# A change to a kernel

A Trainium2 kernel in Tile. Each change is traced through the code before it is run; then its result is given, and at the end why.

## The inputs

From the reference program:

~~~python
kernel_name = 'mk_macaron_d1_jaxref_r4_d3e0fe'
_drawn_inputs = setup_inputs
def setup_inputs(seed: int=0):
    np.random.seed(seed)
    _w = jnp.asarray
    def _L0_attn_setup():
        import jax, jax.numpy as jnp
        import numpy as np
        B_SZ, T, D_IN, H = (8, 256, 256, 256)
        key = jax.random.key(seed)
        ks = jax.random.split(key, 9)
        lim_u = 1.0 / np.sqrt(D_IN)
        return {'x': jax.random.normal(ks[0], (B_SZ, T, D_IN), dtype=jnp.float32), 'W_u': jax.random.uniform(ks[1], (H, D_IN), jnp.float32, -lim_u, lim_u), 'b_u': jax.random.uniform(ks[2], (H,), jnp.float32, -lim_u, lim_u), 'W_g': jax.random.uniform(ks[3], (H, D_IN), jnp.float32, -lim_u, lim_u), 'b_g': jax.random.uniform(ks[4], (H,), jnp.float32, -lim_u, lim_u), 'A': jnp.eye(H, dtype=jnp.float32) * 0.6, 'Bm': jax.random.normal(ks[5], (H, H), dtype=jnp.float32), 'Cm': jax.random.normal(ks[6], (H, H), dtype=jnp.float32), 'D': jax.random.normal(ks[7], (H,), dtype=jnp.float32)}
    _L0_attn_in = _L0_attn_setup()
    def _L0_ffn_setup():
        import math
        import jax, jax.numpy as jnp
        from jax import lax
        import numpy as np
        E = 16
        K = 2
        CF = 1.25
        key = jax.random.key(seed)
        k0, k1, k2, k3, k4 = jax.random.split(key, 5)
        B, S, D, H = (2, 512, 256, 256)
        scale = 0.02
        return {'x': jax.random.normal(k0, (B, S, D), dtype=jnp.float32), 'router_w': jax.random.normal(k1, (D, E), dtype=jnp.float32) * scale, 'gate_w': jax.random.normal(k2, (E, D, H), dtype=jnp.float32) * scale, 'up_w': jax.random.normal(k3, (E, D, H), dtype=jnp.float32) * scale, 'down_w': jax.random.normal(k4, (E, H, D), dtype=jnp.float32) * scale}
    _L0_ffn_in = _L0_ffn_setup()
    _d = {'L0_attn_x': _L0_attn_in['x'], 'L0_attn_W_u': _L0_attn_in['W_u'], 'L0_attn_b_u': _L0_attn_in['b_u'], 'L0_attn_W_g': _L0_attn_in['W_g'], 'L0_attn_b_g': _L0_attn_in['b_g'], 'L0_attn_A': _L0_attn_in['A'], 'L0_attn_Bm': _L0_attn_in['Bm'], 'L0_attn_Cm': _L0_attn_in['Cm'], 'L0_attn_D': _L0_attn_in['D'], 'L0_ffn_router_w': _L0_ffn_in['router_w'], 'L0_ffn_gate_w': _L0_ffn_in['gate_w'], 'L0_ffn_up_w': _L0_ffn_in['up_w'], 'L0_ffn_down_w': _L0_ffn_in['down_w']}
    _x0 = _d['L0_attn_x']
    _d['L0_attn_x'] = jax.random.normal(jax.random.fold_in(jax.random.key(seed), 1), (4, 2048, 256), dtype=_x0.dtype)
    del _x0
    return _d
def setup_inputs(seed=0):
    import zlib
    import numpy as np
    out = dict(_drawn_inputs(seed))
    spreads = {}
    factors = {'L0_attn_b_g': 3.414,
     'L0_attn_D': 3.651,
     'L0_ffn_router_w': 8.0,
     'L0_ffn_gate_w': 8.0,
     'L0_ffn_up_w': 8.0,
     'L0_ffn_down_w': 8.0}
    for name, (base, spread) in spreads.items():
        noise = np.random.default_rng([zlib.crc32(name.encode()), seed]).standard_normal(out[name].shape)
        drawn = base * np.exp(spread * noise) if base else spread * noise
        out[name] = jnp.asarray(drawn.astype(out[name].dtype))
    for name, factor in factors.items():
        out[name] = (out[name] * factor).astype(out[name].dtype)
    return out
~~~

## The kernel

This version passes the check below.

~~~python
from contextlib import ExitStack, nullcontext
import concourse.bass as bass
import concourse.tile as tile
from concourse import mybir
from concourse._compat import with_exitstack
from concourse.masks import make_identity, make_upper_triangular
F32 = mybir.dt.float32
I32 = mybir.dt.int32
AF = mybir.ActivationFunctionType
ALU = mybir.AluOpType
AX = mybir.AxisListType
PSUM = bass.MemoryType.PSUM
DRAM = bass.MemoryType.DRAM
P = 128
D = 256
KC = D // P
E = 16
K = 2
NTOK = 8192
GT = 8
NG = NTOK // (GT * P)
NT = NTOK // P
CAPACITY = 1280
REGION = NTOK + P
NB = (NTOK * K + E * (P - 1)) // P
PER_GROUP = GT * K
LAST = NB - (PER_GROUP * NG - (E - 1))
EPS = 1e-5
AHEAD = 5
C_TOK, C_EXP, C_W = D, D + 1, D + 3
ROW = D + 8
BATCH = 4
T = NTOK // BATCH
L = 32
NC = T // L
NS = BATCH * NC
SUB = 512
def over_last(ap, n):
    return ap.unsqueeze(len(ap.shape)).to_broadcast([*ap.shape, n])
def over_first(ap, n):
    return ap.unsqueeze(1).to_broadcast([ap.shape[0], n, *ap.shape[1:]])
def window(g):
    first = max(0, PER_GROUP * g - (E - 1))
    return first, (NB if g == NG else PER_GROUP * (g + 1) - (E - 1))
def only_after(tc, group, ins, after):
    for a in after:
        tc.add_manual_dep(
            ins,
            a.name,
            mybir.DependencyInfo(mybir.DependencyClass.Sync, mybir.DependencyReason.DATA),
            reason="rows in common",
        )
    tc.declare_no_dep(ins, group=group, keep=list(after), reason="no rows in common")
    tc.add_to_no_dep_group(group, ins)
@with_exitstack
def macaron_kernel(ctx: ExitStack, tc: tile.TileContext, t: dict, out: bass.AP):
    nc = tc.nc
    const = ctx.enter_context(tc.tile_pool(name="const", bufs=1))
    dram = ctx.enter_context(tc.tile_pool(name="dram", bufs=1, space=DRAM))
    def by_group(rows):
        return rows.rearrange("(g j p) d -> g p j d", j=GT, p=P)
    x_in = by_group(t["x"].flatten_outer_dims())
    out_v = by_group(out.flatten_outer_dims())
    ident = const.tile([P, P], F32, name="ident")
    make_identity(nc, ident)
    before = const.tile([P, P], F32, name="before")
    make_upper_triangular(nc, before, val=1.0, diag=False)
    ones = const.tile([P, P], F32, name="ones")
    nc.vector.memset(ones, 1.0)
    rev = const.tile([P, E], F32, name="rev")
    padio = const.tile([P, E], F32, name="padio")
    blk = const.tile([P, NB + 1], F32, name="blk")
    spare = const.tile([P, 1], F32, name="spare")
    dummy = const.tile([P, 1], I32, name="dummy")
    tri = const.tile([P, E, E], F32, name="tri")
    nc.gpsimd.iota(dummy, pattern=[[0, 1]], base=E * REGION, channel_multiplier=1)
    tok = const.tile([P, NT], F32, name="tok")
    with tc.tile_pool(name="count", bufs=1) as cp:
        for dst, step, base, by_p in (
            (rev, -1, E, 0),
            (padio, REGION, 0, 1),
            (blk, 1, 0, 0),
            (spare, 0, K * NTOK, 1),
            (tok, K * P, 0, K),
        ):
            i = cp.tile(list(dst.shape), I32, name="i")
            nc.gpsimd.iota(i, pattern=[[step, dst.shape[1]]], base=base, channel_multiplier=by_p)
            nc.vector.tensor_copy(dst, i)
        up = cp.tile([P, E], F32, name="up")
        nc.vector.tensor_scalar(up, rev, -1.0, float(E), ALU.mult, ALU.add)
        nc.vector.tensor_tensor(tri, over_first(up, E), over_last(up, E), ALU.is_le)
    pad = const.tile([P, ROW], F32, name="pad")
    nc.vector.memset(pad, 0.0)
    nc.vector.memset(pad[:, C_EXP : C_EXP + K], -1.0)
    nc.vector.tensor_copy(pad[:, C_TOK : C_TOK + 1], spare)
    rw = const.tile([P, KC, E], F32, name="rw")
    nc.scalar.dma_start(rw, t["router_w"].rearrange("(k p) e -> p k e", p=P))
    def load_experts(pool):
        w_gu = pool.tile([P, E, KC, 2, D], F32, name="w_gu")
        w_dn = pool.tile([P, E, KC, D], F32, name="w_dn")
        for e in range(0, E, 4):
            s = slice(e, e + 4)
            for n, w in enumerate(("gate_w", "up_w")):
                nc.sync.dma_start(
                    w_gu[:, s, :, n, :].rearrange("p e k h -> p (e k) h"),
                    t[w][s].rearrange("e (k p) h -> p (e k) h", p=P),
                )
            nc.sync.dma_start(
                w_dn[:, s].rearrange("p e k h -> p (e k) h"),
                t["down_w"][s].rearrange("e (k p) h -> p (e k) h", p=P),
            )
        return w_gu, w_dn
    in_order = {mybir.EngineType.PE, mybir.EngineType.Activation, mybir.EngineType.DVE}
    def tile_stats(pool, mv, xt, j):
        st = pool.tile([P, nc.vector.BN_STATS_DIM], F32, name="st")
        nc.vector.bn_stats(st, xt[:, j, :])
        nc.vector.bn_aggr(mv[:, j, :], st)
    def norm_stats(pool, xt):
        mv = pool.tile([P, GT, 2], F32, name="mv")
        for j in range(GT):
            tile_stats(pool, mv, xt, j)
        return mv, norm_scale(pool, mv)
    def norm_scale(pool, mv):
        ve = pool.tile([P, GT], F32, name="ve")
        nc.vector.tensor_scalar_add(ve, mv[:, :, 1], EPS)
        r = pool.tile([P, GT], F32, name="r")
        ri = r.bitcast(I32)
        nc.vector.tensor_single_scalar(ri, ve.bitcast(I32), 1, ALU.logical_shift_right)
        nc.vector.tensor_scalar(ri, ri, -1.0, float(0x5F3759DF), ALU.mult, ALU.add)
        for _ in range(3):
            q = pool.tile([P, GT], F32, name="q")
            nc.vector.scalar_tensor_tensor(q, r, -0.5, r, ALU.mult, ALU.mult)
            nc.vector.tensor_tensor(q, q, ve, ALU.mult)
            rn = pool.tile([P, GT], F32, name="rn")
            nc.vector.scalar_tensor_tensor(rn, q, 1.5, r, ALU.add, ALU.mult)
            r = rn
        return r
    def normalize(dst, src, mv, r, j):
        nc.vector.tensor_scalar(dst, src, mv[:, j, 0:1], r[:, j : j + 1], ALU.subtract, ALU.mult)
    class Half:
        def __init__(self, f):
            self.f = f
            self.x_disp = dram.tile([E * REGION + P, ROW], F32, name=f"x_disp{f}")
            self.puts = []
            self.scatters = [[] for _ in range(NG + 1)]
            self.y_disp = dram.tile([K * NTOK + LAST * P, D], F32, name=f"y_disp{f}")
            self.whole, self.front, self.back = ExitStack(), ExitStack(), ExitStack()
            self.one = self.whole.enter_context(tc.tile_pool(name=f"fone{f}", bufs=1))
            enter = self.front.enter_context
            self.sm = enter(tc.tile_pool(name=f"fsm{f}", bufs=2))
            self.xn = enter(tc.tile_pool(name=f"fxn{f}", bufs=2))
            self.xt = enter(tc.tile_pool(name=f"fxt{f}", bufs=3))
            self.ps_t = enter(tc.tile_pool(name=f"fpt{f}", bufs=1 if f == 1 else 2, space=PSUM))
            self.ps_r = enter(tc.tile_pool(name=f"fpr{f}", bufs=1, space=PSUM))
            self.ps = self.xep = self.wp = None
            self.fe = self.one.tile([P, NB + 1], F32, name="fe")
            self.fr = self.one.tile([P, NB + 1], F32, name="fr")
            nc.vector.memset(self.fe, 0.0)
            nc.vector.memset(self.fr, 0.0)
            self.full = self.one.tile([P, E], F32, name="full0")
            nc.vector.memset(self.full, 0.0)
            self.cum = None
            self.n = None
            self.b = 0
            self.loads, self.maps = [], []
            self.xes, self.xts, self.wts, self.hs, self.hts, self.es = {}, {}, {}, {}, {}, {}
            self.scatter(dummy, pad, 0)
        def scatter(self, idx, src, g):
            i = nc.gpsimd.indirect_dma_start(
                out=self.x_disp[:, :],
                out_offset=bass.IndirectOffsetOnAxis(ap=idx, axis=0),
                in_=src,
                in_offset=None,
            ).ins
            only_after(tc, f"rows{self.f}", i, [])
            self.scatters[g].append(i)
        def group(self, g, xt):
            sm = self.sm
            mv = sm.tile([P, GT, 2], F32, name="mv")
            for j in range(GT):
                tile_stats(sm, mv, xt, j)
                if j % 2:
                    yield
            r = norm_scale(sm, mv)
            xn = self.xn.tile([P, GT, ROW], F32, name="xn")
            lg = self.ps_r.tile([P, GT, E], F32, name="lg")
            nc.vector.memset(xn[:, :, C_W + K :], 0.0)
            nc.vector.tensor_copy(xn[:, :, C_TOK], tok[:, g * GT : (g + 1) * GT])
            yield
            xj = {}
            for i in range(GT + 2):
                if i < GT:
                    normalize(xn[:, i, 0:D], xt[:, i, :], mv, r, i)
                if 1 <= i <= GT:
                    j = i - 1
                    pt = self.ps_t.tile([P, KC, P], F32, name="pt")
                    for k in range(KC):
                        nc.tensor.transpose(pt[:, k, :], xn[:, j, k * P : (k + 1) * P], ident)
                    xj[j] = self.xt.tile([P, KC, P], F32, name="xt")
                    nc.scalar.copy(xj[j], pt)
                if i >= 2:
                    j = i - 2
                    for k in range(KC):
                        nc.tensor.matmul(
                            lg[:, j, :],
                            lhsT=xj[j][:, k, :],
                            rhs=rw[:, k, :],
                            start=k == 0,
                            stop=k == KC - 1,
                        )
                yield
            top = sm.tile([P, GT, K], F32, name="top")
            sel = sm.tile([P, GT, K], F32, name="sel")
            oh = sm.tile([P, GT, K, E], F32, name="oh")
            rest = lg
            for k in range(K):
                nc.vector.tensor_reduce(top[:, :, k], rest, AX.X, ALU.max)
                eq = sm.tile([P, GT, E], F32, name="eq")
                nc.vector.tensor_tensor(eq, rest, over_last(top[:, :, k], E), ALU.is_equal)
                nc.vector.tensor_tensor(eq, eq, over_first(rev, GT), ALU.mult)
                nc.vector.tensor_reduce(sel[:, :, k], eq, AX.X, ALU.max)
                nc.vector.tensor_tensor(
                    oh[:, :, k, :], over_first(rev, GT), over_last(sel[:, :, k], E), ALU.is_equal
                )
                if k < K - 1:
                    rest = sm.tile([P, GT, E], F32, name="rest")
                    nc.vector.scalar_tensor_tensor(
                        rest, oh[:, :, k, :], -1e30, lg, ALU.mult, ALU.add
                    )
                yield
            p = sm.tile([P, GT, E], F32, name="p")
            nc.vector.tensor_tensor(p, lg, over_last(top[:, :, 0], E), ALU.subtract)
            nc.scalar.activation(p, p, AF.Exp)
            rs = sm.tile([P, GT], F32, name="rs")
            nc.vector.tensor_reduce(rs, p, AX.X, ALU.add)
            nc.vector.reciprocal(rs, rs)
            pk = sm.tile([P, GT, K], F32, name="pk")
            nc.vector.tensor_tensor(pk, top, over_last(top[:, :, 0], K), ALU.subtract)
            nc.scalar.activation(pk, pk, AF.Exp)
            nc.vector.scalar_tensor_tensor(pk, pk, 0.5, over_last(rs, K), ALU.mult, ALU.mult)
            yield
            cum = sm.tile([P, GT + 1, K * E], F32, name="cum")
            if g == 0:
                nc.vector.memset(cum[:, 0, :], 0.0)
            else:
                nc.vector.tensor_copy(cum[:, 0, :], self.cum[:, GT, :])
            ohf = oh.rearrange("p j k e -> p j (k e)")
            for j in range(GT):
                nc.vector.tensor_tensor(cum[:, j + 1, :], cum[:, j, :], ohf[:, j, :], ALU.add)
            self.cum = cum
            yield
            pr = self.ps_r.tile([P, GT, K, E], F32, name="pr")
            prf = pr.rearrange("p j k e -> p (j k e)")
            nc.tensor.matmul(
                prf, lhsT=before, rhs=ohf.rearrange("p j s -> p (j s)"), start=True, stop=False
            )
            nc.tensor.matmul(
                prf,
                lhsT=ones,
                rhs=cum[:, 0:GT, :].rearrange("p j s -> p (j s)"),
                start=False,
                stop=True,
            )
            yield
            rk = sm.tile([P, GT, K, E], F32, name="rk")
            nc.scalar.copy(rk, pr)
            both = sm.tile([P, GT, E], F32, name="both")
            nc.vector.tensor_tensor(both, rk[:, :, 0, :], rk[:, :, 1, :], ALU.add)
            m = sm.tile([P, GT, K, E], F32, name="m")
            for k in range(K):
                nc.vector.tensor_tensor(m[:, :, k, :], oh[:, :, k, :], both, ALU.mult)
            yield
            pos = sm.tile([P, GT, K], F32, name="pos")
            nc.vector.tensor_reduce(pos, m, AX.X, ALU.add)
            nc.vector.tensor_tensor(rk, rk, oh, ALU.mult)
            mine = sm.tile([P, GT, K], F32, name="mine")
            nc.vector.tensor_reduce(mine, rk, AX.X, ALU.add)
            nc.vector.scalar_tensor_tensor(
                xn[:, :, C_W : C_W + K], mine, float(CAPACITY), pk, ALU.is_lt, ALU.mult
            )
            nc.vector.tensor_scalar(
                xn[:, :, C_EXP : C_EXP + K], sel, -1.0, float(E), ALU.mult, ALU.add
            )
            rowf = sm.tile([P, GT, K], F32, name="rowf")
            nc.vector.scalar_tensor_tensor(rowf, sel, -float(REGION), pos, ALU.mult, ALU.add)
            row = sm.tile([P, GT, K], I32, name="row")
            nc.vector.tensor_scalar_add(row, rowf, float(E * REGION))
            for j in range(GT):
                for k in range(K):
                    self.scatter(row[:, j, k : k + 1], xn[:, j, :], g)
                yield
            tot = self.ps_r.tile([P, K * E], F32, name="pr")
            nc.tensor.matmul(tot, lhsT=ones, rhs=cum[:, GT, :], start=True, stop=True)
            yield
            cnt = sm.tile([P, K, E], F32, name="cnt")
            nc.scalar.copy(cnt.rearrange("p k e -> p (k e)"), tot)
            n = sm.tile([P, E], F32, name="n")
            nc.vector.tensor_tensor(n, cnt[:, 0, :], cnt[:, 1, :], ALU.add)
            self.n = n
            ni = sm.tile([P, E], I32, name="ni")
            nc.vector.tensor_copy(ni, n)
            nc.vector.tensor_single_scalar(ni, ni, 7, ALU.logical_shift_right)
            full = sm.tile([P, E], F32, name="full")
            nc.vector.tensor_copy(full, ni)
            new = sm.tile([P, E], F32, name="new")
            nc.vector.tensor_tensor(new, full, self.full, ALU.subtract)
            yield
            self.list_blocks(g, self.full, new)
            self.full = full
            if g == NG - 1:
                yield
                self.end_groups()
            yield
            self.make_maps(g)
            if g == NG - 1:
                self.make_maps(NG)
            yield
        def list_blocks(self, g, old, new):
            sm = self.sm
            lo = max(0, PER_GROUP * g - (E - 1))
            hi = min(PER_GROUP * (g + 1), NB + 1) if g < NG else NB + 1
            w = hi - lo
            bs = blk[:, lo:hi]
            base = sm.tile([P, 1], F32, name="base")
            nc.vector.tensor_reduce(base, old, AX.X, ALU.add)
            tr = sm.tile([P, E, E], F32, name="tr")
            nc.vector.tensor_tensor(tr, tri, over_first(new, E), ALU.mult)
            end = sm.tile([P, E], F32, name="end")
            nc.vector.tensor_reduce(end, tr, AX.X, ALU.add)
            nc.vector.tensor_scalar(end, end, base[:, 0:1], None, ALU.add)
            q = sm.tile([P, E], F32, name="qb")
            nc.vector.tensor_tensor(q, old, new, ALU.add)
            nc.vector.tensor_tensor(q, q, end, ALU.subtract)
            dq = sm.tile([P, E], F32, name="dq")
            nc.vector.memset(dq[:, E - 1 : E], 0.0)
            nc.vector.tensor_tensor(dq[:, : E - 1], q[:, 1:], q[:, : E - 1], ALU.subtract)
            le = sm.tile([P, w, E], F32, name="le")
            nc.vector.tensor_tensor(le, over_first(end, w), over_last(bs, E), ALU.is_le)
            eb = sm.tile([P, w], F32, name="eb")
            nc.vector.tensor_reduce(eb, le, AX.X, ALU.add)
            nc.vector.tensor_tensor(le, le, over_first(dq, w), ALU.mult)
            mb = sm.tile([P, w], F32, name="mb")
            nc.vector.tensor_reduce(mb, le, AX.X, ALU.add)
            nc.vector.scalar_tensor_tensor(mb, mb, q[:, 0:1], bs, ALU.add, ALU.add)
            row = sm.tile([P, w], F32, name="rowb")
            nc.vector.tensor_scalar_mul(row, eb, float(REGION))
            nc.vector.scalar_tensor_tensor(row, mb, float(P), row, ALU.mult, ALU.add)
            ok = sm.tile([P, w], F32, name="ok")
            nc.vector.tensor_scalar(ok, bs, base[:, 0:1], None, ALU.is_ge)
            nc.vector.scalar_tensor_tensor(
                ok, eb, float(E) - 0.5, ok, ALU.is_lt, ALU.mult
            )
            for dst, src in ((self.fe, eb), (self.fr, row)):
                nc.vector.tensor_tensor(src, src, ok, ALU.mult)
                nc.vector.tensor_tensor(dst[:, lo:hi], dst[:, lo:hi], src, ALU.add)
            if g == NG:
                none = sm.tile([P, w], F32, name="none")
                nc.vector.tensor_scalar(
                    none, bs, end[:, E - 1 : E], float(E * REGION), ALU.is_ge, ALU.mult
                )
                nc.vector.tensor_tensor(
                    self.fr[:, lo:hi], self.fr[:, lo:hi], none, ALU.add
                )
        def end_groups(self):
            sm = self.sm
            padr = sm.tile([P, E], I32, name="padr")
            nc.vector.tensor_tensor(padr, self.n, padio, ALU.add)
            for e in range(E):
                self.scatter(padr[:, e : e + 1], pad, NG)
            new = sm.tile([P, E], F32, name="new")
            nc.vector.scalar_tensor_tensor(
                new, self.full, -float(P), self.n, ALU.mult, ALU.add
            )
            nc.vector.tensor_single_scalar(new, new, 0.5, ALU.is_ge)
            self.list_blocks(NG, self.full, new)
        def open_experts(self, w_gu, w_dn, alone):
            enter = self.back.enter_context
            f = self.f
            self.w_gu, self.w_dn = w_gu, w_dn
            self.xep = enter(tc.tile_pool(name=f"exe{f}", bufs=6))
            self.wp = enter(tc.tile_pool(name=f"ew{f}", bufs=3))
            self.ps = enter(tc.tile_pool(name=f"ep{f}", bufs=2, space=PSUM))
            self.ps_1 = enter(tc.tile_pool(name=f"eo{f}", bufs=2 if alone else 1, space=PSUM))
        def make_maps(self, g):
            lo, hi = window(g)
            emap = self.one.tile([1, hi - lo], I32, name=f"emap{g}")
            rmap = self.one.tile([1, hi - lo], I32, name=f"rmap{g}")
            eb = self.one.tile([P, hi - lo], F32, name=f"ebs{g}")
            nc.vector.tensor_copy(emap, self.fe[0:1, lo:hi])
            nc.vector.tensor_copy(rmap, self.fr[0:1, lo:hi])
            nc.vector.tensor_copy(eb, self.fe[:, lo:hi])
            for i in range(hi - lo):
                self.maps.append((emap[0:1, i : i + 1], rmap[0:1, i : i + 1], eb[:, i : i + 1], g))
        def load_block(self, b):
            _, rmap, _, g = self.maps[b]
            loads = self.loads
            with tc.issue_after(loads[-4]) if b >= 4 else nullcontext():
                row = nc.sync.value_load(rmap, min_val=0, max_val=E * REGION)
            xe = self.xep.tile([P, ROW], F32, name="xe")
            load = nc.sync.dma_start(xe, self.x_disp[bass.ds(row, P), :]).ins
            only_after(tc, f"rows{self.f}", load, sum(self.scatters[: g + 1], []))
            loads.append(load)
            self.xes[b] = xe
        def turn_block(self, b):
            xe = self.xes[b]
            pt = self.ps_1.tile([P, KC, P], F32, name="bt")
            for k in range(KC):
                nc.tensor.transpose(pt[:, k, :], xe[:, k * P : (k + 1) * P], ident)
            xt = self.wp.tile([P, KC, P], F32, name="xt")
            nc.scalar.copy(xt, pt)
            self.xts[b] = xt
        def weigh_block(self, b):
            xe, wp = self.xes.pop(b), self.wp
            _, _, eb, g = self.maps[b]
            wk = wp.tile([P, K], F32, name="wk")
            w = wp.tile([P, 1], F32, name="w", bufs=8)
            nc.vector.scalar_tensor_tensor(
                wk,
                xe[:, C_EXP : C_EXP + K],
                eb,
                xe[:, C_W : C_W + K],
                ALU.is_equal,
                ALU.mult,
                accum_out=w,
            )
            at = xe[:, C_TOK : C_TOK + 1]
            if g == NG:
                off = wp.tile([P, 1], F32, name="off")
                m = b - (NB - LAST)
                nc.vector.tensor_scalar(off, at, float(K * NTOK), float(m * P), ALU.is_ge, ALU.mult)
                nc.vector.tensor_tensor(off, off, at, ALU.add)
                at = off
            to = wp.tile([P, 1], I32, name="to", bufs=8)
            nc.vector.scalar_tensor_tensor(
                to, xe[:, C_EXP + 1 : C_EXP + 2], eb, at, ALU.is_equal, ALU.add
            )
            self.wts[b] = w, to
        def blocks(self, upto):
            wp, ahead = self.wp, AHEAD
            if self.b == 0:
                for b in range(ahead):
                    self.load_block(b)
                self.turn_block(0)
                self.weigh_block(0)
            last = NB + 2 if upto == NB else upto
            while self.b < last:
                i = self.b
                self.b += 1
                if i + ahead < NB:
                    self.load_block(i + ahead)
                if i < NB:
                    e = nc.tensor.value_load(self.maps[i][0], min_val=0, max_val=E - 1)
                    xt = self.xts.pop(i)
                    gu = self.ps.tile([P, 2, D], F32, name="gu")
                    for k in range(KC):
                        nc.tensor.matmul(
                            gu.rearrange("p n h -> p (n h)"),
                            lhsT=xt[:, k, :],
                            rhs=self.w_gu[:, bass.ds(e, 1), k].rearrange("p a n h -> p (a n h)"),
                            start=k == 0,
                            stop=k == KC - 1,
                        )
                    hg = wp.tile([P, D], F32, name="hg")
                    nc.scalar.activation(hg, gu[:, 0, :], AF.Silu)
                if 1 <= i <= NB:
                    pht = self.ps_1.tile([P, KC, P], F32, name="pht")
                    for k in range(KC):
                        nc.tensor.transpose(
                            pht[:, k, :], self.hs[i - 1][:, k * P : (k + 1) * P], ident
                        )
                    del self.hs[i - 1]
                    ht = wp.tile([P, KC, P], F32, name="ht")
                    nc.scalar.copy(ht, pht)
                    self.hts[i - 1] = ht
                if i < NB:
                    h = wp.tile([P, D], F32, name="h")
                    nc.vector.tensor_tensor(h, hg, gu[:, 1, :], ALU.mult)
                    self.hs[i] = h
                if i + 1 < NB:
                    self.turn_block(i + 1)
                if i >= 2:
                    b = i - 2
                    ht = self.hts.pop(b)
                    w, to = self.wts.pop(b)
                    po = self.ps_1.tile([P, D], F32, name="po")
                    for k in range(KC):
                        nc.tensor.matmul(
                            po,
                            lhsT=ht[:, k, :],
                            rhs=self.w_dn[:, bass.ds(self.es.pop(b) if k else self.es[b], 1), k]
                            .rearrange("p a d -> p (a d)"),
                            start=k == 0,
                            stop=k == KC - 1,
                        )
                    ye = wp.tile([P, D], F32, name="ye", bufs=6)
                    nc.scalar.mul(ye, po, w[:, 0:1])
                    put = nc.gpsimd.indirect_dma_start(
                        out=self.y_disp[:, :],
                        out_offset=bass.IndirectOffsetOnAxis(ap=to, axis=0),
                        in_=ye,
                        in_offset=None,
                    ).ins
                    only_after(tc, f"outputs{self.f}", put, [])
                    self.puts.append(put)
                if i < NB:
                    self.es[i] = e
                if i + 1 < NB:
                    self.weigh_block(i + 1)
                yield
        def combine(self, pool, g, xt):
            yv = self.y_disp[0 : K * NTOK, :].rearrange("(g j p k) d -> g p j k d", j=GT, p=P, k=K)
            n = GT // 2
            for i in range(0, GT, n):
                y = pool.tile([P, n, K, D], F32, name="y")
                load = nc.sync.dma_start(y, yv[g, :, i : i + n]).ins
                only_after(tc, f"outputs{self.f}", load, self.puts)
                for k in range(K):
                    xs = xt[:, i : i + n, :]
                    nc.vector.tensor_tensor(xs, xs, y[:, :, k, :], ALU.add)
    with tc.tile_pool(name="weights1", bufs=1, side="right") as wpool:
        half1 = Half(1)
        xp = half1.back.enter_context(tc.tile_pool(name="xp", bufs=3))
        xt = []
        def load_group():
            if len(xt) < NG:
                xt.append(xp.tile([P, GT, D], F32, name="x"))
                nc.sync.dma_start(xt[-1], x_in[len(xt) - 1])
        for _ in range(3):
            load_group()
        w_gu, w_dn = load_experts(wpool)
        half1.open_experts(w_gu, w_dn, False)
        def groups(first, last):
            for g in range(first, last):
                yield from half1.group(g, xt[g])
                load_group()
        with tc.manual_schedule(engines=in_order):
            for _ in groups(0, 2):
                pass
            side = groups(2, NG)
            for i, _ in enumerate(half1.blocks(NB)):
                for _ in range(3 if i % 4 else 2):
                    next(side, 0)
        half1.back.close()
        half1.front.close()
        half1.whole.close()
    xpool = ctx.enter_context(tc.tile_pool(name="x", bufs=1))
    xg = {}
    right = ExitStack()
    spool = right.enter_context(tc.tile_pool(name="states", bufs=1, side="right"))
    s_all = spool.tile([P, KC, NTOK], F32, name="s_all")
    def at_step(h, i):
        return s_all[:, h, :].rearrange("p (n i) -> p i n", i=L)[:, i, :]
    awp = right.enter_context(tc.tile_pool(name="aw", bufs=1, side="right"))
    def load_square(name, pool=awp):
        w = pool.tile([P, KC, D], F32, name=name)
        nc.scalar.dma_start(w, t[name].rearrange("(k p) d -> p k d", p=P))
        return w
    cm_t = load_square("Cm_t")
    d_b = awp.tile([P, D], F32, name="d_b")
    nc.scalar.dma_start(d_b, t["D"].partition_broadcast(P))
    with ExitStack() as scan:
        sw = scan.enter_context(tc.tile_pool(name="sw", bufs=1))
        wu_t, wg_t, bm_t = (load_square(n, sw) for n in ("Wu_t", "Wg_t", "Bm_t"))
        bias = {}
        for n in ("b_u", "b_g"):
            bias[n] = sw.tile([P, KC], F32, name=n)
            nc.scalar.dma_start(bias[n], t[n])
        pow_t = {}
        a_t = pow_t[1] = load_square("A_t", sw)
        with ExitStack() as ustack:
            enter = ustack.enter_context
            sm = enter(tc.tile_pool(name="usm", bufs=2))
            yp = enter(tc.tile_pool(name="uy", bufs=2))
            xnp = enter(tc.tile_pool(name="uxn", bufs=3))
            big = enter(tc.tile_pool(name="ubig", bufs=1))
            sgp = enter(tc.tile_pool(name="usg", bufs=2))
            pwp = enter(tc.tile_pool(name="upw", bufs=2))
            ps_t = enter(tc.tile_pool(name="upt", bufs=2, space=PSUM))
            ps_u = enter(tc.tile_pool(name="upu", bufs=4, space=PSUM))
            ps_p = enter(tc.tile_pool(name="upp", bufs=2, space=PSUM))
            def times(lhsT, rhs, h, pool, name):
                ps = pool.tile([P, rhs.shape[-1]], F32, name=name)
                for k in range(KC):
                    nc.tensor.matmul(
                        ps,
                        lhsT=lhsT[:, k, h * P : (h + 1) * P],
                        rhs=rhs[:, k, :],
                        start=k == 0,
                        stop=k == KC - 1,
                    )
                return ps
            for g in range(NG):
                xg[g] = xpool.tile([P, GT, D], F32, name=f"x{g}")
                nc.sync.dma_start(xg[g], x_in[g])
                half1.combine(yp, g, xg[g])
                mv, r = norm_stats(sm, xg[g])
                xt = big.tile([P, KC, GT * P], F32, name="xt")
                for j in range(GT):
                    xn = xnp.tile([P, D], F32, name="xn")
                    normalize(xn, xg[g][:, j, :], mv, r, j)
                    pt = ps_t.tile([P, KC, P], F32, name="pt")
                    for k in range(KC):
                        nc.tensor.transpose(pt[:, k, :], xn[:, k * P : (k + 1) * P], ident)
                    nc.scalar.copy(xt[:, :, j * P : (j + 1) * P], pt)
                subs = [slice(s, s + SUB) for s in range(0, GT * P, SUB)]
                u = big.tile([P, KC, GT * P], F32, name="u")
                for s in subs:
                    for h in range(KC):
                        ps = times(wu_t, xt[:, :, s], h, ps_u, "ps")
                        nc.scalar.activation(u[:, h, s], ps, AF.Gelu, bias=bias["b_u"][:, h : h + 1])
                for s in subs:
                    for h in range(KC):
                        ps = times(wg_t, xt[:, :, s], h, ps_u, "ps")
                        sg = sgp.tile([P, SUB], F32, name="sg")
                        nc.scalar.activation(sg, ps, AF.Sigmoid, bias=bias["b_g"][:, h : h + 1])
                        nc.vector.tensor_tensor(u[:, h, s], u[:, h, s], sg, ALU.mult)
                for s in subs:
                    t0 = g * GT * P + s.start
                    for h in range(KC):
                        ps = times(bm_t, u[:, :, s], h, ps_u, "ps")
                        nc.vector.tensor_copy(s_all[:, h, t0 : t0 + SUB], ps)
            m = load_square("A", pwp)
            mt = a_t
            power = 1
            while power < T // 2:
                power *= 2
                sq = pwp.tile([P, KC, D], F32, name="sq") if power < T // 2 else None
                sq_t = (sw if power >= L else pwp).tile(
                    [P, KC, D], F32, name=f"pow{power}" if power >= L else "sq_t"
                )
                for h in range(KC):
                    nc.scalar.copy(sq_t[:, h, :], times(m, mt, h, ps_p, "pp"))
                    if sq is not None:
                        nc.scalar.copy(sq[:, h, :], times(mt, m, h, ps_p, "pp"))
                m, mt = sq, sq_t
                pow_t[power] = sq_t
        fp = scan.enter_context(tc.tile_pool(name="sf", bufs=2))
        gp = scan.enter_context(tc.tile_pool(name="sg", bufs=1))
        pss = scan.enter_context(tc.tile_pool(name="sps", bufs=2, space=PSUM))
        def step(lhsT, rhs, n):
            ps = [pss.tile([P, NS], F32, name=f"ps{h}") for h in range(KC)]
            for k in range(KC):
                for h in range(KC):
                    nc.tensor.matmul(
                        ps[h][:, :n],
                        lhsT=lhsT[:, k, h * P : (h + 1) * P],
                        rhs=rhs[k],
                        start=k == 0,
                        stop=k == KC - 1,
                    )
            return ps
        carry = [gp.tile([P, BATCH, NC + 1], F32, name=f"carry{h}") for h in range(KC)]
        for h in range(KC):
            nc.vector.memset(carry[h][:, :, 0:1], 0.0)
        f = [at_step(h, 0) for h in range(KC)]
        for i in range(1, L):
            ps = step(a_t, f, NS)
            nf = []
            for h in range(KC):
                if i < L - 1:
                    dst = fp.tile([P, NS], F32, name=f"f{h}")
                    nc.vector.tensor_tensor(dst, ps[h], at_step(h, i), ALU.add)
                    nf.append(dst)
                else:
                    nc.vector.tensor_tensor(
                        carry[h][:, :, 1:],
                        ps[h].rearrange("p (b c) -> p b c", b=BATCH),
                        at_step(h, i).rearrange("p (b c) -> p b c", b=BATCH),
                        ALU.add,
                    )
            f = nf
        s = 1
        while s < NC:
            n = NC - s
            ps = step(pow_t[L * s], [c[:, :, 1 : 1 + n] for c in carry], BATCH * n)
            for h in range(KC):
                dst = carry[h][:, :, 1 + s :]
                nc.vector.tensor_tensor(
                    dst, ps[h][:, : BATCH * n].rearrange("p (b c) -> p b c", b=BATCH), dst, ALU.add
                )
            s *= 2
        f = [c[:, :, 0:NC] for c in carry]
        for i in range(L):
            ps = step(a_t, f, NS)
            f = []
            for h in range(KC):
                dst = fp.tile([P, NS], F32, name=f"f{h}")
                nc.vector.tensor_tensor(dst, ps[h], at_step(h, i), ALU.add)
                nc.scalar.copy(at_step(h, i), dst)
                f.append(dst)
    half2 = Half(2)
    with tc.tile_pool(name="yt", bufs=3) as ytp, tc.tile_pool(
        name="yps", bufs=3, space=PSUM
    ) as yps:
        for g in range(NG):
            for j in range(GT):
                t0 = (g * GT + j) * P
                py = yps.tile([P, D], F32, name="py")
                for k in range(KC):
                    nc.tensor.matmul(
                        py,
                        lhsT=s_all[:, k, t0 : t0 + P],
                        rhs=cm_t[:, k, :],
                        start=k == 0,
                        stop=k == KC - 1,
                    )
                yt = ytp.tile([P, D], F32, name="yt")
                nc.vector.tensor_tensor(yt, py, d_b, ALU.add)
                nc.vector.tensor_tensor(xg[g][:, j, :], xg[g][:, j, :], yt, ALU.add)
            for _ in half2.group(g, xg[g]):
                pass
    half2.front.close()
    right.close()
    with tc.tile_pool(name="weights2", bufs=1, side="right") as wpool:
        w_gu, w_dn = load_experts(wpool)
        half2.open_experts(w_gu, w_dn, True)
        with tc.manual_schedule(engines=in_order):
            for _ in half2.blocks(NB):
                pass
        half2.back.close()
        half2.whole.close()
    with tc.tile_pool(name="yo", bufs=4) as yop:
        for g in range(NG):
            half2.combine(yop, g, xg[g])
            nc.scalar.dma_start(out_v[g], xg[g])
def kernel(
    L0_attn_x,
    L0_attn_W_u,
    L0_attn_b_u,
    L0_attn_W_g,
    L0_attn_b_g,
    L0_attn_A,
    L0_attn_Bm,
    L0_attn_Cm,
    L0_attn_D,
    L0_ffn_router_w,
    L0_ffn_gate_w,
    L0_ffn_up_w,
    L0_ffn_down_w,
):
    import numpy as np
    import concourse.bacc as bacc
    from concourse.bass_utils import run_bass_kernel_spmd
    def turned(w):
        return np.ascontiguousarray(np.asarray(w).T)
    def by_partition(b):
        return turned(np.asarray(b).reshape(KC, P))
    arrays = {
        "x": np.asarray(L0_attn_x),
        "Wu_t": turned(L0_attn_W_u),
        "Wg_t": turned(L0_attn_W_g),
        "b_u": by_partition(L0_attn_b_u),
        "b_g": by_partition(L0_attn_b_g),
        "A": np.asarray(L0_attn_A),
        "A_t": turned(L0_attn_A),
        "Bm_t": turned(L0_attn_Bm),
        "Cm_t": turned(L0_attn_Cm),
        "D": np.asarray(L0_attn_D),
        "router_w": np.asarray(L0_ffn_router_w),
        "gate_w": np.asarray(L0_ffn_gate_w),
        "up_w": np.asarray(L0_ffn_up_w),
        "down_w": np.asarray(L0_ffn_down_w),
    }
    arrays = {f"in_{n}_dram": np.ascontiguousarray(a) for n, a in arrays.items()}
    nc = bacc.Bacc("TRN2", target_bir_lowering=False, num_devices=1)
    aps = {
        n[3:-5]: nc.dram_tensor(n, a.shape, mybir.dt.from_np(a.dtype), kind="ExternalInput").ap()
        for n, a in arrays.items()
    }
    out = nc.dram_tensor("out_dram", (BATCH, T, D), F32, kind="ExternalOutput").ap()
    with tile.TileContext(nc) as tc:
        macaron_kernel(tc, aps, out)
    r = run_bass_kernel_spmd(nc, [arrays], core_ids=[0])
    return r.results[0]["out_dram"]
~~~

## The check

Each version is built for the chip and then run in the instruction-level simulator with its race detector on. The run must end, and the outputs must be finite and agree with the reference within bounds. A version can fail by a data race, a semaphore race, a deadlock, NaN or inf, wrong values, a read of memory that it has not written, or a refusal by the build. The simulator fills memory that was never written with NaN and refuses most reads of bytes that still belong to an earlier tile. Tile gives a tile its slot at its first write; tiles of one tag take their slots in the order in which the code first writes them, while other ready work may be reordered; a deadlock over slots is found when the kernel is built.

## Change 1, to the kernel above

~~~diff
--- before.py
+++ after.py
@@ -26,6 +26,8 @@
 PER_GROUP = GT * K
 LAST = NB - (PER_GROUP * NG - (E - 1))
 EPS = 1e-5
+SLOT = 0.95
+LAG = 3
 AHEAD = 5
 C_TOK, C_EXP, C_W = D, D + 1, D + 3
 ROW = D + 8
@@ -120,7 +122,7 @@
         for j in range(GT):
             tile_stats(pool, mv, xt, j)
         return mv, norm_scale(pool, mv)
-    def norm_scale(pool, mv):
+    def norm_scale_steps(pool, mv):
         ve = pool.tile([P, GT], F32, name="ve")
         nc.vector.tensor_scalar_add(ve, mv[:, :, 1], EPS)
         r = pool.tile([P, GT], F32, name="r")
@@ -134,7 +136,15 @@
             rn = pool.tile([P, GT], F32, name="rn")
             nc.vector.scalar_tensor_tensor(rn, q, 1.5, r, ALU.add, ALU.mult)
             r = rn
+            yield 0.6
         return r
+    def norm_scale(pool, mv):
+        steps = norm_scale_steps(pool, mv)
+        while True:
+            try:
+                next(steps)
+            except StopIteration as end:
+                return end.value
     def normalize(dst, src, mv, r, j):
         nc.vector.tensor_scalar(dst, src, mv[:, j, 0:1], r[:, j : j + 1], ALU.subtract, ALU.mult)
     class Half:
@@ -179,27 +189,26 @@
             mv = sm.tile([P, GT, 2], F32, name="mv")
             for j in range(GT):
                 tile_stats(sm, mv, xt, j)
-                if j % 2:
-                    yield
-            r = norm_scale(sm, mv)
+                yield 0.6
+            r = yield from norm_scale_steps(sm, mv)
             xn = self.xn.tile([P, GT, ROW], F32, name="xn")
             lg = self.ps_r.tile([P, GT, E], F32, name="lg")
             nc.vector.memset(xn[:, :, C_W + K :], 0.0)
             nc.vector.tensor_copy(xn[:, :, C_TOK], tok[:, g * GT : (g + 1) * GT])
-            yield
+            yield 0.3
             xj = {}
-            for i in range(GT + 2):
+            for i in range(GT + LAG + 1):
                 if i < GT:
                     normalize(xn[:, i, 0:D], xt[:, i, :], mv, r, i)
-                if 1 <= i <= GT:
-                    j = i - 1
+                if 0 <= i - LAG < GT:
+                    j = i - LAG
                     pt = self.ps_t.tile([P, KC, P], F32, name="pt")
                     for k in range(KC):
                         nc.tensor.transpose(pt[:, k, :], xn[:, j, k * P : (k + 1) * P], ident)
                     xj[j] = self.xt.tile([P, KC, P], F32, name="xt")
                     nc.scalar.copy(xj[j], pt)
-                if i >= 2:
-                    j = i - 2
+                if i > LAG:
+                    j = i - LAG - 1
                     for k in range(KC):
                         nc.tensor.matmul(
                             lg[:, j, :],
@@ -208,7 +217,7 @@
                             start=k == 0,
                             stop=k == KC - 1,
                         )
-                yield
+                yield 0.5
             top = sm.tile([P, GT, K], F32, name="top")
             sel = sm.tile([P, GT, K], F32, name="sel")
             oh = sm.tile([P, GT, K, E], F32, name="oh")
@@ -217,8 +226,10 @@
                 nc.vector.tensor_reduce(top[:, :, k], rest, AX.X, ALU.max)
                 eq = sm.tile([P, GT, E], F32, name="eq")
                 nc.vector.tensor_tensor(eq, rest, over_last(top[:, :, k], E), ALU.is_equal)
+                yield 0.6
                 nc.vector.tensor_tensor(eq, eq, over_first(rev, GT), ALU.mult)
                 nc.vector.tensor_reduce(sel[:, :, k], eq, AX.X, ALU.max)
+                yield 0.6
                 nc.vector.tensor_tensor(
                     oh[:, :, k, :], over_first(rev, GT), over_last(sel[:, :, k], E), ALU.is_equal
                 )
@@ -227,18 +238,20 @@
                     nc.vector.scalar_tensor_tensor(
                         rest, oh[:, :, k, :], -1e30, lg, ALU.mult, ALU.add
                     )
-                yield
+                yield 0.6
             p = sm.tile([P, GT, E], F32, name="p")
             nc.vector.tensor_tensor(p, lg, over_last(top[:, :, 0], E), ALU.subtract)
             nc.scalar.activation(p, p, AF.Exp)
+            yield 0.3
             rs = sm.tile([P, GT], F32, name="rs")
             nc.vector.tensor_reduce(rs, p, AX.X, ALU.add)
             nc.vector.reciprocal(rs, rs)
             pk = sm.tile([P, GT, K], F32, name="pk")
             nc.vector.tensor_tensor(pk, top, over_last(top[:, :, 0], K), ALU.subtract)
             nc.scalar.activation(pk, pk, AF.Exp)
+            yield 0.6
             nc.vector.scalar_tensor_tensor(pk, pk, 0.5, over_last(rs, K), ALU.mult, ALU.mult)
-            yield
+            yield 0.2
             cum = sm.tile([P, GT + 1, K * E], F32, name="cum")
             if g == 0:
                 nc.vector.memset(cum[:, 0, :], 0.0)
@@ -247,8 +260,9 @@
             ohf = oh.rearrange("p j k e -> p j (k e)")
             for j in range(GT):
                 nc.vector.tensor_tensor(cum[:, j + 1, :], cum[:, j, :], ohf[:, j, :], ALU.add)
+                if j % 4 == 3:
+                    yield 0.8
             self.cum = cum
-            yield
             pr = self.ps_r.tile([P, GT, K, E], F32, name="pr")
             prf = pr.rearrange("p j k e -> p (j k e)")
             nc.tensor.matmul(
@@ -261,18 +275,20 @@
                 start=False,
                 stop=True,
             )
-            yield
+            yield 0.3
             rk = sm.tile([P, GT, K, E], F32, name="rk")
             nc.scalar.copy(rk, pr)
+            yield 0.3
             both = sm.tile([P, GT, E], F32, name="both")
             nc.vector.tensor_tensor(both, rk[:, :, 0, :], rk[:, :, 1, :], ALU.add)
             m = sm.tile([P, GT, K, E], F32, name="m")
             for k in range(K):
                 nc.vector.tensor_tensor(m[:, :, k, :], oh[:, :, k, :], both, ALU.mult)
-            yield
+            yield 0.9
             pos = sm.tile([P, GT, K], F32, name="pos")
             nc.vector.tensor_reduce(pos, m, AX.X, ALU.add)
             nc.vector.tensor_tensor(rk, rk, oh, ALU.mult)
+            yield 0.9
             mine = sm.tile([P, GT, K], F32, name="mine")
             nc.vector.tensor_reduce(mine, rk, AX.X, ALU.add)
             nc.vector.scalar_tensor_tensor(
@@ -281,6 +297,7 @@
             nc.vector.tensor_scalar(
                 xn[:, :, C_EXP : C_EXP + K], sel, -1.0, float(E), ALU.mult, ALU.add
             )
+            yield 0.8
             rowf = sm.tile([P, GT, K], F32, name="rowf")
             nc.vector.scalar_tensor_tensor(rowf, sel, -float(REGION), pos, ALU.mult, ALU.add)
             row = sm.tile([P, GT, K], I32, name="row")
@@ -288,10 +305,10 @@
             for j in range(GT):
                 for k in range(K):
                     self.scatter(row[:, j, k : k + 1], xn[:, j, :], g)
-                yield
+                yield 0.4
             tot = self.ps_r.tile([P, K * E], F32, name="pr")
             nc.tensor.matmul(tot, lhsT=ones, rhs=cum[:, GT, :], start=True, stop=True)
-            yield
+            yield 0.3
             cnt = sm.tile([P, K, E], F32, name="cnt")
             nc.scalar.copy(cnt.rearrange("p k e -> p (k e)"), tot)
             n = sm.tile([P, E], F32, name="n")
@@ -304,17 +321,16 @@
             nc.vector.tensor_copy(full, ni)
             new = sm.tile([P, E], F32, name="new")
             nc.vector.tensor_tensor(new, full, self.full, ALU.subtract)
-            yield
-            self.list_blocks(g, self.full, new)
+            yield 0.9
+            yield from self.list_blocks(g, self.full, new)
             self.full = full
             if g == NG - 1:
-                yield
-                self.end_groups()
-            yield
+                yield from self.end_groups()
             self.make_maps(g)
+            yield 0.5
             if g == NG - 1:
                 self.make_maps(NG)
-            yield
+                yield 0.5
         def list_blocks(self, g, old, new):
             sm = self.sm
             lo = max(0, PER_GROUP * g - (E - 1))
@@ -325,34 +341,44 @@
             nc.vector.tensor_reduce(base, old, AX.X, ALU.add)
             tr = sm.tile([P, E, E], F32, name="tr")
             nc.vector.tensor_tensor(tr, tri, over_first(new, E), ALU.mult)
+            yield 0.6
             end = sm.tile([P, E], F32, name="end")
             nc.vector.tensor_reduce(end, tr, AX.X, ALU.add)
             nc.vector.tensor_scalar(end, end, base[:, 0:1], None, ALU.add)
+            yield 0.7
             q = sm.tile([P, E], F32, name="qb")
             nc.vector.tensor_tensor(q, old, new, ALU.add)
             nc.vector.tensor_tensor(q, q, end, ALU.subtract)
             dq = sm.tile([P, E], F32, name="dq")
             nc.vector.memset(dq[:, E - 1 : E], 0.0)
             nc.vector.tensor_tensor(dq[:, : E - 1], q[:, 1:], q[:, : E - 1], ALU.subtract)
+            yield 0.6
             le = sm.tile([P, w, E], F32, name="le")
             nc.vector.tensor_tensor(le, over_first(end, w), over_last(bs, E), ALU.is_le)
+            yield 0.7
             eb = sm.tile([P, w], F32, name="eb")
             nc.vector.tensor_reduce(eb, le, AX.X, ALU.add)
+            yield 0.7
             nc.vector.tensor_tensor(le, le, over_first(dq, w), ALU.mult)
+            yield 0.7
             mb = sm.tile([P, w], F32, name="mb")
             nc.vector.tensor_reduce(mb, le, AX.X, ALU.add)
+            yield 0.7
             nc.vector.scalar_tensor_tensor(mb, mb, q[:, 0:1], bs, ALU.add, ALU.add)
             row = sm.tile([P, w], F32, name="rowb")
             nc.vector.tensor_scalar_mul(row, eb, float(REGION))
             nc.vector.scalar_tensor_tensor(row, mb, float(P), row, ALU.mult, ALU.add)
+            yield 0.7
             ok = sm.tile([P, w], F32, name="ok")
             nc.vector.tensor_scalar(ok, bs, base[:, 0:1], None, ALU.is_ge)
             nc.vector.scalar_tensor_tensor(
                 ok, eb, float(E) - 0.5, ok, ALU.is_lt, ALU.mult
             )
+            yield 0.4
             for dst, src in ((self.fe, eb), (self.fr, row)):
                 nc.vector.tensor_tensor(src, src, ok, ALU.mult)
                 nc.vector.tensor_tensor(dst[:, lo:hi], dst[:, lo:hi], src, ALU.add)
+                yield 0.4
             if g == NG:
                 none = sm.tile([P, w], F32, name="none")
                 nc.vector.tensor_scalar(
@@ -367,12 +393,13 @@
             nc.vector.tensor_tensor(padr, self.n, padio, ALU.add)
             for e in range(E):
                 self.scatter(padr[:, e : e + 1], pad, NG)
+                yield 0.2
             new = sm.tile([P, E], F32, name="new")
             nc.vector.scalar_tensor_tensor(
                 new, self.full, -float(P), self.n, ALU.mult, ALU.add
             )
             nc.vector.tensor_single_scalar(new, new, 0.5, ALU.is_ge)
-            self.list_blocks(NG, self.full, new)
+            yield from self.list_blocks(NG, self.full, new)
         def open_experts(self, w_gu, w_dn, alone):
             enter = self.back.enter_context
             f = self.f
@@ -462,6 +489,7 @@
                         )
                     hg = wp.tile([P, D], F32, name="hg")
                     nc.scalar.activation(hg, gu[:, 0, :], AF.Silu)
+                yield
                 if 1 <= i <= NB:
                     pht = self.ps_1.tile([P, KC, P], F32, name="pht")
                     for k in range(KC):
@@ -478,6 +506,7 @@
                     self.hs[i] = h
                 if i + 1 < NB:
                     self.turn_block(i + 1)
+                yield
                 if i >= 2:
                     b = i - 2
                     ht = self.hts.pop(b)
@@ -534,12 +563,17 @@
                 yield from half1.group(g, xt[g])
                 load_group()
         with tc.manual_schedule(engines=in_order):
-            for _ in groups(0, 2):
+            one, two = groups(0, 1), groups(1, 2)
+            for i, _ in enumerate(one):
+                if i >= GT:
+                    next(two)
+            for _ in two:
                 pass
-            side = groups(2, NG)
-            for i, _ in enumerate(half1.blocks(NB)):
-                for _ in range(3 if i % 4 else 2):
-                    next(side, 0)
+            side, time = groups(2, NG), 0.0
+            for _ in half1.blocks(NB):
+                time += SLOT
+                while time > 0:
+                    time -= next(side, SLOT)
         half1.back.close()
         half1.front.close()
         half1.whole.close()
~~~

### Trace

1. The diff in order.
 - Constants `SLOT`, `LAG` are added.
 - `norm_scale` becomes the generator `norm_scale_steps`, yielding once per Newton pass. Tags `ve`, `r`, `q`, `rn` are unchanged, in the caller's pool.
 - `group` gets many more yields. Its transposes trail the normalizations by 3 and its router matmuls by 4 (tags `pt`, `xt`, `lg`).
 - `list_blocks` and `end_groups` become generators, driven by `yield from`.
 - `blocks` gets two more yields per trip.
 - The driver interleaves group 0 with group 1, group 1 trailing, then meters groups 2 to 7 by `time`. The two groups share `self.sm` (bufs=2), `self.xn` (2), `self.xt` (3), the PSUM pools (1) and the attributes `self.cum`, `self.full`, `self.n`.

2. Do the wrappers still deliver values? `norm_scale` catches `StopIteration` and returns `end.value`; `norm_stats` uses it in the middle layer. In `group`, `r = yield from` gives the last `rn`. Both calls of `list_blocks` and the one of `end_groups` use `yield from`, so no body is skipped.

3. Yields of one group, numbered from 0. Statistics are 0 to 7, Newton passes 8, 9, 10, and the `xn` setup 11. The main loop has 12 trips, i=0..11, at 12 to 23, with `normalize` for trip i just before yield 12+i, so the last one (i=7) precedes yield 19. Top-k is 24 to 29; `p` is before 30; 31, 32 follow; `cum` is 33, 34; `pr` 35; `rk` 36; 37 to 39; scatters 40 to 47; `tot` 48; `new` is before 49. `list_blocks` yields 11 times, 50 to 60, and the maps come before 61.
 The driver has `if i >= GT: next(two)`, so when group 0 stands at yield i, group 1 runs to yield i-8.

4. Loop range: with LAG=3, transposes handle j=0..7 at i=3..10 and matmuls j=0..7 at i=4..11. Every j is covered and `xj[j]` exists one trip before its use. Three `xt` slots suffice for two live tiles of one group.

5. Could the single `lg` bank deadlock? Group 1's first `lg` matmul is at its yield 16, when group 0 stands at 24; group 0 still reads `lg` up to `p`, before 30. The PE would wait for that DVE read. Group 0's DVE work from 24 to 30 needs only `lg`, the constant `rev`, and `top`, `eq`, `sel`, `oh`, `rest`, which DVE itself writes; group 1's DVE work there is `normalize`. Neither needs a later PE or ACT instruction. ACT may stall at group 1's `scalar.copy(xj[j], pt)`, but `p`'s subtraction does not need ACT. The wait resolves.

6. Does `sm` with two slots carry both groups' Newton chains? The lines are `rn = pool.tile([P, GT], F32, name="rn")`, `scalar_tensor_tensor(rn, q, 1.5, r, ...)`, `r = rn`.
 Group 0: rn1 takes slot A, rn2 takes B while reading A, and rn3 takes A while reading B. rn3 is the returned `r`, read by every `normalize` through i=7, before yield 19.
 Group 1 writes its rn1 at its yield 8, with group 0 at 16 (normalize 0 to 4 traced). It takes B.
 Group 1 writes its rn2 at its yield 9, with group 0 at 17 (normalize 5 traced). That instruction reads rn1 in B, so B is live. Slot A holds group 0's rn3, still to be read by normalize 6 (yield 18) and 7 (yield 19).
 No slot of `rn` is free for this write.

7. Can the release still arrive? The writer of rn2 and the readers normalize 6 and 7 are all `nc.vector` instructions. The block is under `tc.manual_schedule(engines=in_order)` and `in_order` names `EngineType.DVE`, so DVE keeps the traced order: rn2 precedes normalize 6 and 7. rn2 waits for slot A, A waits for normalize 7, and normalize 7 stands behind rn2 on the same engine. That is a cycle, independent of data. The body of `manual_schedule` is not printed; the argument takes its engine set as its name says. The old driver ran the groups one after another, so normalize 7 always preceded the next chain.

8. Remaining shared state. `self.cum` is set by group 0 before yield 35 and read by group 1 after its 32, with group 0 at 41: in order. The `pr` tag alternates g0 `pr`, g1 `pr` (group 0 at 43, copied at 44), g0 `tot` (48): each is read before the next write.
 `self.full` is different. Group 0 sets `self.full = full` only after its `list_blocks`, before its yield 61. Group 1 evaluates `new = full - self.full` before its yield 49, with group 0 at 57, and passes `self.full` at its yield 50, with group 0 at 58. Both see the zeroed `full0`. Group 1 would list group 0's full blocks again with `base` 0, adding into `fe` and `fr` a second time over their shared window: wrong experts and rows, even without the cycle.

9. Metering: a group costs about 33.9, and a trip of `blocks` gives 3 × 0.95 = 2.85. Group 2's maps (index 17 on) are first needed at trip 12, after 34.2. They suffice, narrowly. An exhausted `side` returns `SLOT`, so the `while` ends.

10. Two faults stand. The slot cycle on `rn` is met first, when slots are assigned in the build, and does not depend on values. The stale `self.full` would give wrong values only if a build got that far. The forecast is a deadlock, found by the builder at group 1's second Newton pass.

Verdict before the run: it deadlocks (chance of passing: 3 in 100).

### Result

The version deadlocked.

~~~text
DeadlockException: Deadlock detected!
Tile rn_289 (needed by I-290, InstTensorScalarPtr from kernel.py::137) is waiting for a slot of tag 'rn' (without tag= or offset=, a tile's tag is its name) of pool 'fsm1' (bufs=2); all of that tag's slots are held by rn_227, rn_276.
Tile x_693 (needed by I-694, InstDMACopy from kernel.py::556) is waiting for a slot of tag 'x' (without tag= or offset=, a tile's tag is its name) of pool 'xp' (bufs=3); all of that tag's slots are held by x_143, x_145, x_147.
If the tiles on a line above must be live at the same time, raise bufs= for their tag or give some of them another tag.
  line 805, in kernel: with tile.TileContext(nc) as tc:
~~~

## Trying a fix

Steps 6 and 7 found it: rn_289 is group 1's second Newton result, rn_227 group 0's final scale and rn_276 group 1's first. x_693 follows, since x_143 awaits the same normalizations. More `rn` slots cure it; step 8's stale `self.full` needs publishing before the yield.

~~~diff
--- before.py
+++ after.py
@@ -134,5 +134,5 @@
             nc.vector.scalar_tensor_tensor(q, r, -0.5, r, ALU.mult, ALU.mult)
             nc.vector.tensor_tensor(q, q, ve, ALU.mult)
-            rn = pool.tile([P, GT], F32, name="rn")
+            rn = pool.tile([P, GT], F32, name="rn", bufs=4)
             nc.vector.scalar_tensor_tensor(rn, q, 1.5, r, ALU.add, ALU.mult)
             r = rn
@@ -322,7 +322,7 @@
             new = sm.tile([P, E], F32, name="new")
             nc.vector.tensor_tensor(new, full, self.full, ALU.subtract)
+            old, self.full = self.full, full
             yield 0.9
-            yield from self.list_blocks(g, self.full, new)
-            self.full = full
+            yield from self.list_blocks(g, old, new)
             if g == NG - 1:
                 yield from self.end_groups()
~~~

At most three `rn` tiles are live together, and with four slots even strict rotation reuses only finished ones. The two extra slots cost 64 bytes per partition. Group 1 now subtracts group 0's `full`, published eight yields earlier, and `end_groups` still sees group 7's. The single `lg` bank waits only for earlier-reachable DVE work, and group 2's maps arrive by 33.4 against 34.2. The remaining risk is another slot or ordering fault hidden behind the first. Chance of passing: 88 in 100.

The patched version passed the check.

The run confirms that the deadlock is gone and that outputs agree with the reference; the patched version was not run on a chip. The patch cures the slot cycle and keeps the interleaving, for 64 bytes per partition in each pool that holds `rn`. No run tested either hunk alone, so the need for the `self.full` hunk and the sufficiency of three slots rest on the code.

## Why change 1 failed

The deciding rule comes from the message and the settled slot behaviour: a tile takes its slot at its first write. Under a fixed engine order, when no slot is free, that write must not be traced before a read that has to free one if the read stands behind the write on the same engine or otherwise depends on it. A write on another engine may wait for a read traced later, as the `lg` matmul of step 5 does, as long as that read does not wait for it.

The earlier kernel had the same two-slot tag; finishing one group before the next protected it, and with it the store to `self.full`.

On a chip. The build stops while the instructions are being ordered, so no program exists and nothing reaches a chip.

The trace in hindsight. The forecast was right. Steps 6 and 7 decided it, and the message confirms tag and pool.

Step 7 rests on the unprinted body of `manual_schedule`; the result fits its reading. Step 8's stale `self.full` is real in the code, but no run showed it alone. The patched version lacks this fault: `old, self.full = self.full, full` now stands before `yield 0.9`. The patched version ran with the metering of step 9, 33.9 per group against 34.2 before trip 12, and passed.

To carry over. When two generators that share a pool are interleaved under a fixed engine order, list for each tag the tiles live at each first write, those that the write itself reads included, with special attention to a result returned under the same tag as its temporaries. Check also when each shared attribute is stored against when the trailing generator reads it.
